# A change to a kernel

A Trainium2 kernel in raw Bass. Each change is traced through the code before it is run; then its result is given, and at the end why.

## The inputs

The reference program's inputs, by name, type and shape:

~~~text
L0_attn_x: float32 [4, 1024, 256]
L0_attn_q_w: float32 [256, 256]
L0_attn_k_w: float32 [256, 256]
L0_attn_v_w: float32 [256, 256]
L0_attn_q_b: float32 [256]
L0_attn_k_b: float32 [256]
L0_attn_v_b: float32 [256]
L0_attn_out_w: float32 [256, 256]
L0_attn_out_b: float32 [256]
L0_ffn_ln1_w: float32 [256]
L0_ffn_ln2_w: float32 [256]
L0_ffn_Wq: float32 [256, 256]
L0_ffn_Wk: float32 [256, 256]
L0_ffn_Wv: float32 [256, 256]
L0_ffn_Wo: float32 [256, 256]
L0_ffn_A: float32 [256, 16]
L0_ffn_B: float32 [16, 1024]
L0_ffn_W_in_base: float32 [1024, 256]
L0_ffn_W_up_base: float32 [1024, 256]
L0_ffn_W_down: float32 [256, 1024]
~~~

## The kernel

This version passes the check below. Parts that the changes do not touch are left out, as marked.

~~~python
from contextlib import ExitStack
import numpy as np
import concourse.bass as bass
from concourse import mybir
F32 = mybir.dt.float32
BF16 = mybir.dt.bfloat16
F32R = mybir.dt.float32r
ALU = mybir.AluOpType
ACT = mybir.ActivationFunctionType
AX = mybir.AxisListType
P = 128
B, S, D = 4, 1024, 256
H, HD = 16, 16
F = 1024
R = 16
KC = D // P
FC = F // P
CH = 512
CT = CH // P
HALVES = S // CH
GH = 4
GROUPS = B * H // GH
GD = GH * HD
NG = H // GH
ST = S // P
VW = 32
PARTS = 3
Q_PARTS = [0, 0, 1, 1, 0, 2]
K_PARTS = [0, 1, 0, 1, 2, 0]
SROWS = HD * len(Q_PARTS)
AROWS = SROWS + 2
SETS = 3
# ... lines 33 to 37 left out
AHEAD = 2
LN_EPS, RMS_EPS = 1e-5, 1e-6
MOD_SCALE = 0.1
MASKED = -1e30
class Program:
    def __init__(self, nc, ctx, a, out):
        self.nc, self.ctx, self.a, self.out = nc, ctx, a, out
    def sb(self, name, shape, dt=F32, ctx=None):
        return (ctx or self.ctx).enter_context(self.nc.sbuf_tensor(name, shape, dt))
    def ps(self, name, shape, ctx, dt=F32):
        return ctx.enter_context(self.nc.psum_tensor(name, shape, dt))
    def sem(self, name):
        return self.ctx.enter_context(self.nc.semaphore(name))
def build(nc, a, out):
    with ExitStack() as ctx:
        p = Program(nc, ctx, a, out)
        p.q_scr = [nc.dram_tensor(f"q_scr{n}", (PARTS, B * D, S), BF16, kind="Internal").ap() for n in range(2)]
        p.k_scr = [nc.dram_tensor(f"k_scr{n}", (PARTS, B * D, S), BF16, kind="Internal").ap() for n in range(2)]
        p.v_scr = [nc.dram_tensor(f"v_scr{n}", (GROUPS, S, GH * VW), F32, kind="Internal").ap() for n in range(2)]
        p.att_scr = [nc.dram_tensor(f"att_scr{n}", (GROUPS, S, GD), F32, kind="Internal").ap() for n in range(2)]
        p.u_scr = nc.dram_tensor("u_scr", (B * S, D), F32, kind="Internal").ap()
        p.zT_scr = nc.dram_tensor("zT_scr", (D, B * S), F32, kind="Internal").ap()
        p.ident = p.sb("ident", [P, P])
        p.ident_bf = p.sb("ident_bf", [P, P], BF16)
# ... lines 62 to 72 stand in the diff
                attention(p, 1, causal=True, behind=weights)
            feed_forward(p, weights)
def constants(p):
# ... lines 76 to 87 stand in the diff
            nc.gpsimd.memset(p.ident_bf[:], 0.0).then_inc(zeroed, 1)
            nc.gpsimd.memset(p.causal[:], 0.0).then_inc(zeroed, 1)
# ... lines 90 to 99 left out
def wait_apart(p, eng, sem, value):
    eng.wait_ge(sem, value)
# ... lines 102 to 107 stand in the diff
                     vout[:, :, hg * GH:(hg + 1) * GH, :].rearrange("p t h c -> p t (h c)")).then_inc(stored, 16)
def project_rope(p):
    nc, a = p.nc, p.a
    with ExitStack() as ctx:
        def sb(name, shape, dt=F32):
            return p.sb("r_" + name, shape, dt, ctx)
        def sem(name):
            return p.sem("r_" + name)
        NAMES = ("v", "q", "qr", "k", "kr")
        w = sb("w", [P, len(NAMES), KC, D])
        w_half = [sb(f"w_{n}", [P, len(NAMES), KC, D], F32R) for n in ("hi", "lo")]
# ... lines 119 to 126 left out
        xnT = [[sb(f"xnT_{n}{h}", [P, KC, CH], F32R) for n in ("hi", "lo")] for h in range(2)]
# ... lines 128 to 131 left out
        parts = [sb(f"parts{u}", [P, PARTS, CH], BF16) for u in range(2 * KC)]
        vout = [sb(f"v{h}", [P, CT, H, VW]) for h in range(2)]
# ... lines 134 to 145 stand in the diff
        UB = UC * HALVES
        N_LOADS = 4
        HALF_PAIRS = ((0, 0), (0, 1), (1, 0))
        def chunk(b, h):
            return b * HALVES + h
        def unit(b, h, u):
            return b * UB + (h * UC + u)
# ... lines 153 to 158 left out
        with nc.Block() as block:
            @block.sync
            def _(sp):
                for u in range(UC):
# ... lines 163 to 178 stand in the diff
                    wait_apart(p, sp, vout_free[h], 16 * NG * (B + 1))
            @block.gpsimd
            def _(pool):
# ... lines 182 to 191 left out
                def step(this, turned, normed):
                    for u in range(UC):
                        add(*this, u)
                        if u:
                            last_part(*this, u - 1)
                    last_part(*this, UC - 1)
                for j in range(len(NAMES)):
                    pool.wait_ge(hi_made, j + 1)
# ... lines 200 to 205 stand in the diff
            @block.scalar
            def _(act):
# ... lines 208 to 214 stand in the diff
                def round_turned(b, h):
                    act.wait_ge(t_done, chunk(b, h) + 1 + AHEAD)
# ... lines 217 to 226 left out
                def step(this, turned, normed):
                    if normed:
                        root(*normed)
                    for u in range(UC):
                        if u == 2 and turned:
                            round_turned(*turned)
                        first_part(*this, u)
                        if u:
                            second_part(*this, u - 1)
# ... lines 236 to 242 stand in the diff
                steps(act, step)
            @block.vector
            def _(dve):
# ... lines 246 to 308 left out
                normalize(0, 1)
# ... lines 310 to 316 stand in the diff
            def _(pe):
# ... lines 318 to 325 left out
                def step(this, turned, normed):
# ... lines 327 to 336 left out
                    for u in range(UC):
# ... lines 338 to 341 left out
                        for j in range(2):
                            name = 1 + 2 * (u // KC) + j
                            for kc in range(KC):
                                for i, (wh, xh) in enumerate(HALF_PAIRS):
                                    last = nc.tensor.matmul(pair_ps[u % 2][:, j, :], w_half[wh][:, name, kc, m * P:(m + 1) * P], xnT[h][xh][:, kc, :],
                                                            start=kc == 0 and i == 0, stop=kc == KC - 1 and i == 2)
                        last.then_inc(pair_done, 1)
                pe.sem_inc(t_done, AHEAD)
# ... lines 350 to 366 stand in the diff
        o_sb = sb("o", [P, S])
        rden = sb("rden", [P, ST * GH])
        o_out = sb("oout", [P, ST * GH, HD])
# ... lines 370 to 376 stand in the diff
        o_copied, rden_done, stored = sem("o_copied"), sem("rden_done"), sem("stored")
        LOADS = 2 * len(Q_PARTS) + 1
# ... lines 379 to 385 stand in the diff
        RG = SCORES + 2
# ... lines 387 to 392 left out
        for kt in range(ST):
# ... lines 394 to 418 left out
            return ring[number % 2]
# ... lines 420 to 433 stand in the diff
                        sp.dma_start(qa[s][SROWS + j:SROWS + j + 1, :, :].rearrange("o h (t q) -> o (h t) q", q=P),
                                     neg_max[:, j, :]).then_inc(neg_in, 16)
                def store(g, units_before):
                    wait_apart(p, sp, ring_free, units_before + 1 + AHEAD)
                    sp.dma_start(att_scr[bass.ds(g, 1), :, :].rearrange("o (t p) c -> p (o t) c", p=P),
                                 o_out[:].rearrange("p (t h) c -> p t (h c)", h=GH)).then_inc(stored, 16)
                def body(g, k, more, where):
# ... lines 441 to 467 stand in the diff
                    if heads[0] == 0 and kt >= 2:
                        act.wait_ge(pv_done, ADDS * g + add_no[kt - 2, HALVES - 1] + 1)
# ... lines 470 to 542 left out
            def _(pe):
# ... lines 544 to 576 left out
                def keys_by_queries(g, s, n):
# ... lines 578 to 580 left out
                    for c, lo, hi in banks_of(kt):
# ... lines 582 to 589 stand in the diff
                        last.then_inc(s_full, 1)
# ... lines 591 to 604 left out
                def body(g, k, i, units):
# ... lines 606 to 624 left out
                    steps(g + 1, (k + 1) % SETS, 0, TURN, (g, k), between(False))
# ... lines 626 to 632 stand in the diff
                turn_max(0, SCORES, slot(SCORES), SCORES)
                pe.wait_ge(loaded[1], 16 * LOADS)
# ... lines 635 to 647 left out
def load_attention(sp, scr, b, h, att, loaded):
    for hg in range(NG):
        sp.dma_start(att[:, :, hg * GD:(hg + 1) * GD],
# ... lines 651 to 666 stand in the diff
        u = [sb(f"u{h}", [P, CT, D]) for h in range(2)]
        z = [sb(f"z{h}", [P, CT, D]) for h in range(2)]
        zT = [sb(f"zT{h}", [P, KC, CH]) for h in range(2)]
        stats = [[sb(f"stats{j}{h}", [P, CT, 6]) for h in range(2)] for j in range(2)]
        mv = [[sb(f"mv{j}{h}", [P, CT, 2]) for h in range(2)] for j in range(2)]
        scaled, square = [sb(f"scaled{h}", [P, CT]) for h in range(2)], [sb(f"square{h}", [P, CT]) for h in range(2)]
# ... lines 673 to 675 left out
        parts = [sb(f"parts{k}", [P, PARTS, CH], BF16) for k in range(2 * KC)]
        vout = [sb(f"v{h}", [P, CT, H, VW]) for h in range(2)]
        attT_ps = p.ps("f_attT_ps", [P, KC, CH], ctx)
# ... lines 679 to 686 stand in the diff
# ... lines 687 to 690 left out
        part_done = [sem(f"part{n}_done") for n in range(PARTS)]
        v_done, v_copied = sem("v_done"), sem("v_copied")
        parts_free = [sem(f"parts_free{k}") for k in range(2 * KC)]
        vout_free = [sem(f"vout_free{h}") for h in range(2)]
        u_free = [sem(f"u_free{h}") for h in range(2)]
# ... lines 696 to 702 stand in the diff
            return b * UB + (h * UC + i)
        def steps(eng, step):
# ... lines 705 to 709 left out
        with nc.Block() as block:
            @block.sync
            def _(sp):
                def load(b, h):
                    wait_apart(p, sp, att_turned, chunk(b, h) + 1)
                    load_attention(sp, p.att_scr[0], b, h, att[h], att_in[h])
                def step(b, h, ahead):
                    n = chunk(b, h)
                    if ahead:
                        load(*ahead)
                    wait_apart(p, sp, u_done, CT * (n + 1))
                    sp.dma_start(p.u_scr[bass.ds(n * CH, CH), :].rearrange("(t p) c -> p t c", p=P), u[h][:]).then_inc(u_free[h], 16)
                    wait_apart(p, sp, zT_done, n + 2)
                    sp.dma_start(p.zT_scr[:, bass.ds(n * CH, CH)].rearrange("(k p) t -> p k t", p=P), zT[h][:]).then_inc(zT_free[h], 16)
                    wait_apart(p, sp, v_copied, n + 2)
                    store_v(sp, p.v_scr[1], b, h, vout[h], vout_free[h])
                    for i in range(UC):
                        m = i % KC
                        scr = (p.q_scr if i < KC else p.k_scr)[1]
                        wait_apart(p, sp, part_done[2], unit(b, h, i) + 1 + AHEAD)
                        sp.dma_start(scr[:, bass.ds(b * D + m * P, P), h * CH:(h + 1) * CH].rearrange("a r t -> r a t"),
                                     parts[i][:]).then_inc(parts_free[i], 16)
                for i in range(UC):
                    sp.sem_inc(parts_free[i], 16)
                for h in range(2):
# ... lines 735 to 750 stand in the diff
                    wait_apart(p, sp, vout_free[h], 16 * NG * (B + 1))
                    wait_apart(p, sp, u_free[h], 16 * (B + 1))
                    wait_apart(p, sp, zT_free[h], 16 * (B + 1))
            @block.gpsimd
            def _(pool):
# ... lines 756 to 764 left out
                def step(b, h, norms, front):
                    if norms:
                        residual(*norms)
                    last_parts(b, h, range(UC))
                for h in range(2):
                    nc.gpsimd.memset(vout[h][:], 1.0).then_inc(v_ones, 1)
                pool.sem_inc(part_done[2], AHEAD)
                residual(0, 0)
# ... lines 773 to 782 stand in the diff
# ... lines 783 to 830 left out
            def _(dve):
# ... lines 832 to 892 left out
                dve.sem_inc(v_copied, 1)
# ... lines 894 to 910 stand in the diff
                def turn(ps, src, done):
                    for kc in range(KC):
# ... lines 913 to 930 left out
                def step(b, h, norms, front):
# ... lines 932 to 941 left out
                    for i in range(UC):
# ... lines 943 to 947 left out
                        last.then_inc(unit_done, 1)
                    if front:
# ... lines 950 to 960 stand in the diff
        def sb(name, shape, dt=F32, ctx=lasting):
            return p.sb("g_" + name, shape, dt, ctx)
        self.p = p
        shapes = {"gate": [P, KC, F], "up": [P, KC, F], "down": [P, FC, D], "a": [P, KC, P]}
        self.hi = {n: sb(f"hi_{n}", shape, F32R) for n, shape in shapes.items()}
        self.lo = {n: sb(f"lo_{n}", shape, F32R) for n, shape in shapes.items()}
# ... lines 967 to 977 stand in the diff
        nc, a, whole = self.p.nc, self.p.a, self.whole
        def step(instruction):
            self.steps += 1
            instruction.then_inc(self.stepped, 1)
            pool.wait_ge(self.stepped, self.steps)
# ... lines 983 to 995 left out
        for kc in range(KC):
            step(nc.gpsimd.tensor_scalar(whole[:, kc * P:(kc + 1) * P], self.a[:, kc, :, :].rearrange("p r c -> p (r c)"), self.ln2[:, kc:kc + 1], None, ALU.mult))
        self.split(step, "a", whole[:, 0:KC * P])
        rep, rest, part = whole[:, 0:F], whole[:, F:2 * F], self.b_part
# ... lines 1000 to 1005 left out
        step(nc.gpsimd.tensor_tensor(part[2][:], rest, part[1][:], ALU.subtract))
        for j in range(PARTS):
# ... lines 1008 to 1013 stand in the diff
        step(self.p.nc.gpsimd.tensor_tensor(lo, whole, hi.bitcast(F32), ALU.subtract))
    def products(self, name):
        hi, lo = self.hi[name], self.lo[name]
        return ((hi, 0), (hi, 1), (lo, 0))
def feed_forward(p, w):
    nc = p.nc
    with ExitStack() as ctx:
        def sb(name, shape, dt=F32):
# ... lines 1022 to 1041 stand in the diff
        gate_ps = [p.ps(f"g_gate_ps{j}", [P, CH], ctx) for j in range(2)]
# ... lines 1043 to 1049 stand in the diff
        gate_done, up_done, silu_done, product_done, hi_done, hidden_done = (
            sem(n) for n in ("gate_done", "up_done", "silu_done", "product_done", "hi_done", "hidden_done"))
# ... lines 1052 to 1058 stand in the diff
            return b * HALVES + h
        def chunks(eng, step):
# ... lines 1061 to 1064 left out
            step((B - 1, 1), None)
# ... lines 1066 to 1087 stand in the diff
                for h in range(2):
                    wait_apart(p, sp, result_free[h], 16 * (B + 1))
            @block.gpsimd
# ... lines 1091 to 1104 stand in the diff
                        pool.wait_ge(mn_done, tile + 1 + CT)
                        nc.gpsimd.tensor_tensor(result[h][:, t, :], tile_of(p.x_all, tile), m[:, t, :], ALU.add).then_inc(result_done, 1)
# ... lines 1107 to 1110 left out
            @block.scalar
# ... lines 1112 to 1136 stand in the diff
                            z_hi(*following)
                        gate(*this, f)
                        if f:
                            round_hidden(*this, f - 1)
                        if f == FC - 2 and following:
                            turned(*following)
                    round_hidden(*this, FC - 1)
                    if following:
                        modulate(*following)
# ... lines 1146 to 1152 stand in the diff
                chunks(act, step)
            @block.vector
            def _(dve):
                def modulate(b, h):
# ... lines 1157 to 1167 stand in the diff
                    dve.wait_ge(modh_second, 3 * n + 3)
                    nc.vector.tensor_tensor(parts[Q3, :], modh_rest[Q3, :], modh_mid[Q3, :], ALU.subtract).then_inc(modh_packed, 1)
                def step(this, following):
                    b, h = this
                    c = chunk(b, h)
                    for f in range(FC):
                        n = c * FC + f
# ... lines 1175 to 1184 stand in the diff
                        nc.vector.tensor_tensor(m[:, tiles, :], down_ps[:, tiles, :], u[h][:, tiles, :], ALU.add).then_inc(m_done, 1)
# ... lines 1186 to 1202 left out
            def _(pe):
# ... lines 1204 to 1223 left out
                def step(this, following):
                    b, h = this
                    c = chunk(b, h)
                    for f in range(FC):
# ... lines 1228 to 1231 left out
                        for kc in range(KC):
# ... lines 1233 to 1239 stand in the diff
                    if following:
# ... lines 1241 to 1265 left out
    rows = np.arange(P) % half
# ... lines 1267 to 1273 left out
    for rep, part in enumerate(B_PARTS):
# ... lines 1275 to 1310 left out
~~~

## The check

Each version is built for the chip and then run in the instruction-level simulator with its race detector on. The run must end, and the outputs must be finite and agree with the reference within bounds. A version can fail by a data race, a semaphore race, a deadlock, NaN or inf, wrong values, a read of memory that it has not written, or a refusal by the build. The simulator fills memory that was never written with NaN and refuses most reads of bytes that still belong to an earlier tile. The race detector takes semaphore waits and drains, with what follows from them, as order. Queue order serves between TensorE's matmuls and transposes, except in the row-tile case below; on another engine it does not order a compute instruction's write after an earlier compute instruction's read, whatever the distance. It also counts as data races, when nothing orders them, two engines on one PSUM bank and 32-partition quadrant, reads included; two matmuls from different row tiles of one tiling mode into one bank and quadrant; and two Pool instructions in which different Q7 cores both read or both write the same 16 partitions, the cores being counted from each operand's start partition. A wait on an engine's compute instruction covers its earlier compute instructions. Most reads of SBUF or PSUM bytes last written under another tensor's name are refused, padding included.

## Change 1, to the kernel above

~~~diff
--- before.py
+++ after.py
@@ -62,11 +62,17 @@
         p.causal = p.sb("causal", [P, 2, P], BF16)
         p.eps = p.sb("eps", [P, 2])
         p.x_all = p.sb("x_all", [P, B * ST, D])
+        p.qa = [p.sb(f"q{s}", [P, GH, S], BF16) for s in range(SETS)]
+        p.ka = [p.sb(f"k{s}", [P, GH, S], BF16) for s in range(SETS)]
+        p.va = [p.sb(f"v{s}", [P, ST, GH, VW]) for s in range(SETS)]
+        p.loaded = [[p.sem(f"loaded{n}_{s}") for s in range(SETS)] for n in range(2)]
         p.waits_apart = p.sem("waits_apart")
         constants(p)
         project_rope(p)
-        attention(p, 0, causal=False)
-        project_ffn(p)
+        with ExitStack() as lasting:
+            inputs = ProjectionInputs(p, lasting)
+            attention(p, 0, causal=False, behind=inputs)
+            project_ffn(p, inputs)
         with ExitStack() as lasting:
             with ExitStack() as passing:
                 weights = FfnWeights(p, lasting, passing)
@@ -76,12 +82,16 @@
     nc = p.nc
     x_rows = [(h * CH, (h + 1) * CH) for h in range(HALVES)] + [(b * S, (b + 1) * S) for b in range(1, B)]
     p.x_in = [p.sem(f"x_in{n}") for n in range(len(x_rows))]
+    def load_x(sp, n):
+        lo, hi = x_rows[n]
+        sp.dma_start(p.x_all[:, lo // P:hi // P, :], p.a["x"][lo:hi, :].rearrange("(t p) c -> p t c", p=P)).then_inc(p.x_in[n], 16)
+    p.load_x = load_x
     zeroed, shaped = p.sem("const_zeroed"), p.sem("constants_shaped")
     with nc.Block() as block:
         @block.sync
         def _(sp):
-            for n, (lo, hi) in enumerate(x_rows):
-                sp.dma_start(p.x_all[:, lo // P:hi // P, :], p.a["x"][lo:hi, :].rearrange("(t p) c -> p t c", p=P)).then_inc(p.x_in[n], 16)
+            for n in range(HALVES):
+                load_x(sp, n)
         @block.gpsimd
         def _(pool):
             nc.gpsimd.memset(p.ident[:], 0.0).then_inc(zeroed, 1)
@@ -102,6 +112,13 @@
     eng.sem_inc(p.waits_apart, 1)
 def rows_in(w):
     return w.rearrange("(k p) n -> p k n", p=P)
+def load_group(p, sp, layer, g, s):
+    rows = bass.ds(g * GD, GD)
+    for j in range(len(Q_PARTS)):
+        for t, scr, part in ((p.qa[s], p.q_scr[layer], Q_PARTS[j]), (p.ka[s], p.k_scr[layer], K_PARTS[j])):
+            sp.dma_start(t[j * HD:(j + 1) * HD, :, :], scr[part, rows, :].rearrange("(h d) t -> d h t", d=HD)).then_inc(p.loaded[layer][s], 16)
+    sp.dma_start(p.va[s][:].rearrange("p t h c -> p t (h c)"),
+                 p.v_scr[layer][bass.ds(g, 1), :, :].rearrange("o (t p) c -> p (o t) c", p=P)).then_inc(p.loaded[layer][s], 16)
 def store_v(sp, scr, b, h, vout, stored):
     for hg in range(NG):
         sp.dma_start(scr[bass.ds(b * NG + hg, 1), h * CH:(h + 1) * CH, :].rearrange("o (t p) c -> p (o t) c", p=P),
@@ -134,12 +151,13 @@
         t_ps = p.ps("r_t_ps", [P, KC, CH], ctx)
         pair_ps = [p.ps(f"r_pair_ps{u}", [P, 2, CH], ctx) for u in range(2)]
         v_ps = p.ps("r_v_ps", [P, CT, D], ctx)
-        w_in, hi_made, lo_made = sem("w_in"), sem("w_hi_made"), sem("w_lo_made")
+        w_in, tables_in, hi_made, lo_made = sem("w_in"), sem("tables_in"), sem("w_hi_made"), sem("w_lo_made")
         stats_done, mv_done, sd_done, rstd_done, xn_done = (sem(n) for n in ("stats_done", "mv_done", "sd_done", "rstd_done", "xn_done"))
         t_done, hi_done, lo_done, pair_done = sem("t_done"), sem("hi_done"), sem("lo_done"), sem("pair_done")
         cos_done, sin_done, sum_done, rest_done = sem("cos_done"), sem("sin_done"), sem("sum_done"), sem("rest_done")
         part_done = [sem(f"part{n}_done") for n in range(PARTS)]
         v_done, v_copied, v_ones = sem("v_done"), sem("v_copied"), sem("v_ones")
+        ones_set = sem("ones_set")
         parts_free = [sem(f"parts_free{u}") for u in range(2 * KC)]
         vout_free = [sem(f"vout_free{h}") for h in range(2)]
         UC = 2 * KC
@@ -163,16 +181,28 @@
                     sp.sem_inc(parts_free[u], 16)
                 for h in range(HALVES):
                     sp.sem_inc(vout_free[h], 16 * NG)
-                with sp.Fori(0, B) as b:
+                sp.wait_ge(w_in, 16 * len(NAMES))
+                for n in range(HALVES, len(p.x_in)):
+                    p.load_x(sp, n)
+                def store(b, h):
+                    wait_apart(p, sp, v_copied, chunk(b, h) + 2)
+                    store_v(sp, p.v_scr[0], b, h, vout[h], vout_free[h])
+                    for u in range(UC):
+                        m = u % KC
+                        scr = (p.q_scr if u < KC else p.k_scr)[0]
+                        wait_apart(p, sp, part_done[2], unit(b, h, u) + 1 + AHEAD)
+                        sp.dma_start(scr[:, bass.ds(b * D + m * P, P), h * CH:(h + 1) * CH].rearrange("a r t -> r a t"),
+                                     parts[u][:]).then_inc(parts_free[u], 16)
+                with sp.Fori(0, B - 1) as b:
                     for h in range(HALVES):
-                        wait_apart(p, sp, v_copied, chunk(b, h) + 2)
-                        store_v(sp, p.v_scr[0], b, h, vout[h], vout_free[h])
-                        for u in range(UC):
-                            m = u % KC
-                            scr = (p.q_scr if u < KC else p.k_scr)[0]
-                            wait_apart(p, sp, part_done[2], unit(b, h, u) + 1 + AHEAD)
-                            sp.dma_start(scr[:, bass.ds(b * D + m * P, P), h * CH:(h + 1) * CH].rearrange("a r t -> r a t"),
-                                         parts[u][:]).then_inc(parts_free[u], 16)
+                        store(b, h)
+                for u in range(UC):
+                    sp.wait_ge(parts_free[u], 16 * (HALVES + 1))
+                for h in range(HALVES):
+                    sp.wait_ge(vout_free[h], 16 * NG * 2)
+                for h in range(HALVES):
+                    load_group(p, sp, 0, h, h)
+                    store(B - 1, h)
                 for u in range(UC):
                     wait_apart(p, sp, parts_free[u], 16 * (B * HALVES + 1))
                 for h in range(HALVES):
@@ -200,6 +230,10 @@
                     nc.gpsimd.tensor_tensor(w_half[1][:, j, :, :], w[:, j, :, :], w_half[0][:, j, :, :].bitcast(F32), ALU.subtract).then_inc(lo_made, 1)
                 for h in range(2):
                     nc.gpsimd.memset(vout[h][:], 1.0).then_inc(v_ones, 1)
+                pool.wait_ge(v_ones, 2)
+                for s in range(SETS):
+                    nc.gpsimd.memset(p.ka[s][SROWS:AROWS, :, :], 1.0).then_inc(ones_set, 1)
+                    pool.wait_ge(ones_set, s + 1)
                 pool.sem_inc(sum_done, AHEAD)
                 pool.sem_inc(part_done[2], AHEAD)
                 steps(pool, step)
@@ -208,7 +242,7 @@
                 for j, n in enumerate(NAMES):
                     act.dma_start(w[:, j, :, :], rows_in(a["w_" + n])).then_inc(w_in, 16)
                 for t, n in ((bias, "qk_bias"), (vbias, "v_bias"), (cos, "cos"), (sin, "sin")):
-                    act.dma_start(t[:], a[n]).then_inc(w_in, 16)
+                    act.dma_start(t[:], a[n]).then_inc(tables_in, 16)
                 def root(b, h):
                     act.wait_ge(mv_done, CT * (chunk(b, h) + 1))
                     nc.scalar.activation(sd[h][:], mv[h][:, :, 1], ACT.Sqrt, bias=p.eps[:, 0:1]).then_inc(sd_done, 1)
@@ -236,7 +270,7 @@
                     second_part(*this, UC - 1)
                 root(0, 0)
                 root(0, 1)
-                act.wait_ge(w_in, 16 * (N_LOADS + len(NAMES)))
+                act.wait_ge(w_in, 16 * len(NAMES))
                 for j in range(len(NAMES)):
                     nc.scalar.copy(w_half[0][:, j, :, :], w[:, j, :, :]).then_inc(hi_made, 1)
                 round_turned(0, 0)
@@ -310,7 +344,7 @@
                 rest_turned(0, 0)
                 for load in range(2, len(p.x_in)):
                     dve.wait_ge(p.x_in[load], 16)
-                dve.wait_ge(w_in, 16 * (N_LOADS + len(NAMES)))
+                dve.wait_ge(tables_in, 16 * N_LOADS)
                 dve.wait_ge(v_ones, 2)
                 steps(dve, step)
             @block.tensor
@@ -350,17 +384,14 @@
                 turn(0, 0)
                 pe.wait_ge(lo_made, len(NAMES))
                 steps(pe, step)
-def attention(p, layer, causal, behind=None):
+def attention(p, layer, causal, behind):
     nc = p.nc
-    q_scr, k_scr, v_scr, att_scr = p.q_scr[layer], p.k_scr[layer], p.v_scr[layer], p.att_scr[layer]
+    qa, ka, va, loaded, att_scr = p.qa, p.ka, p.va, p.loaded[layer], p.att_scr[layer]
     with ExitStack() as ctx:
         def sb(name, shape, dt=F32):
             return p.sb(f"a{layer}_" + name, shape, dt, ctx)
         def sem(name):
             return p.sem(f"a{layer}_" + name)
-        qa = [sb(f"q{s}", [AROWS, GH, S], BF16) for s in range(SETS)]
-        ka = [sb(f"k{s}", [AROWS, GH, S], BF16) for s in range(SETS)]
-        va = [sb(f"v{s}", [P, ST, GH, VW]) for s in range(SETS)]
         probs = [sb(f"p{j}", [P, GH, S]) for j in range(2)]
         row_max = [sb(f"rmax{s}", [P, GH, ST]) for s in range(SETS)]
         neg_max = sb("negmax", [GH * ST, 2, P], BF16)
@@ -370,7 +401,6 @@
         ring = [p.ps(f"a{layer}_ring{j}", [P, S], ctx) for j in range(2)]
         s_ps = [p.ps(f"a{layer}_s{j}", [P, CH], ctx) for j in range(2)]
         o_ps = p.ps(f"a{layer}_o_ps", [P, S], ctx)
-        loaded, ones_set = [sem(f"loaded{s}") for s in range(SETS)], sem("ones_set")
         ring_full, ring_free = sem("ring_full"), sem("ring_free")
         neg_hi_done, neg_in = sem("neg_hi_done"), sem("neg_in")
         s_full, exp_done, pv_done = sem("s_full"), sem("exp_done"), sem("pv_done")
@@ -379,7 +409,7 @@
         STEPS = ST * GH
         TURN = 2 * GH
         SCORES = GH * ST
-        LEAD = 12 if causal else 6
+        LEAD = 16 if causal else 6
         SCORED_AT = STEPS - LEAD
         MAX_AT = SCORED_AT + (2 if causal else 0)
         OUT_AT = GH + 2
@@ -420,14 +450,6 @@
         with nc.Block() as block:
             @block.sync
             def _(sp):
-                def load(g, s):
-                    rows = bass.ds(g * GD, GD)
-                    for j in range(len(Q_PARTS)):
-                        for t, scr, part in ((qa[s], q_scr, Q_PARTS[j]), (ka[s], k_scr, K_PARTS[j])):
-                            sp.dma_start(t[j * HD:(j + 1) * HD, :, :],
-                                         scr[part, rows, :].rearrange("(h d) t -> d h t", d=HD)).then_inc(loaded[s], 16)
-                    sp.dma_start(va[s][:].rearrange("p t h c -> p t (h c)"),
-                                 v_scr[bass.ds(g, 1), :, :].rearrange("o (t p) c -> p (o t) c", p=P)).then_inc(loaded[s], 16)
                 def place_max(units_before, s):
                     wait_apart(p, sp, ring_free, units_before + 1 + AHEAD)
                     for j in range(2):
@@ -441,27 +463,25 @@
                     place_max(START + g * RG + where["max", 0], (k + 1) % SETS)
                     if more:
                         wait_apart(p, sp, pv_done, ADDS * (g + 1))
-                        load(g + SETS, k)
+                        load_group(p, sp, layer, g + SETS, k)
                     store(g, START + g * RG + where["out", 0])
                 sp.sem_inc(stored, 16)
                 sp.sem_inc(neg_in, 32)
-                for g in range(SETS):
-                    load(g, g)
+                for g in range(HALVES, SETS):
+                    load_group(p, sp, layer, g, g)
                 place_max(SCORES, 0)
                 with sp.Fori(0, (GROUPS - SETS) // SETS) as i:
                     for k in range(SETS):
                         body(i * SETS + k, k, True, place)
                 for g in range((GROUPS - SETS) // SETS * SETS, GROUPS - 1):
                     body(g, g % SETS, g + SETS < GROUPS, last_place if g == GROUPS - 2 else place)
+                sp.wait_ge(stored, 16 * (NG + 1))
+                behind.load_first(sp)
                 store(GROUPS - 1, END)
                 sp.wait_ge(stored, 16 * (GROUPS + 1))
             @block.gpsimd
             def _(pool):
-                for s in range(SETS):
-                    nc.gpsimd.memset(ka[s][SROWS:AROWS, :, :], 1.0).then_inc(ones_set, 1)
-                    pool.wait_ge(ones_set, s + 1)
-                if behind:
-                    behind.prepare(pool)
+                behind.prepare(pool)
             @block.scalar
             def _(act):
                 def exps(g, kt, before=None, heads=range(GH)):
@@ -582,8 +602,8 @@
                         m = exp_no[kt, h, c]
                         pe.wait_ge(exp_done, EXPS * g + m + 1)
                         diagonal = causal and lo == kt * P
-                        last = nc.tensor.matmul(s_ps[m % 2][:, lo - c * CH:hi - c * CH], ka[s][:, h, kt * P:(kt + 1) * P],
-                                                qa[s][:, h, lo:hi], start=True, stop=not diagonal)
+                        last = nc.tensor.matmul(s_ps[m % 2][:, lo - c * CH:hi - c * CH], ka[s][0:AROWS, h, kt * P:(kt + 1) * P],
+                                                qa[s][0:AROWS, h, lo:hi], start=True, stop=not diagonal)
                         if diagonal:
                             last = nc.tensor.matmul(s_ps[m % 2][:, lo - c * CH:lo - c * CH + P], p.ident_bf[:], p.causal[:, 1, :],
                                                     start=False, stop=True)
@@ -626,7 +646,6 @@
                 def first_between(n):
                     u = n + LEAD
                     score(1, u, SCORES + 1 + u, slot(SCORES + 1 + u))
-                pe.wait_ge(ones_set, SETS)
                 pe.wait_ge(loaded[0], 16 * LOADS)
                 for u in range(SCORES):
                     score(0, u, u, slot(u))
@@ -651,16 +670,41 @@
                      scr[bass.ds(b * NG + hg, 1), h * CH:(h + 1) * CH, :].rearrange("o (t p) c -> p (o t) c", p=P)).then_inc(loaded, 16)
 def tile_of(x, n):
     return x[:, bass.ds(n, 1), :].rearrange("p o c -> p (o c)")
-def project_ffn(p):
-    nc, a = p.nc, p.a
+class ProjectionInputs:
+    def __init__(self, p, lasting):
+        def sb(name, shape):
+            return p.sb("f_" + name, shape, F32, lasting)
+        self.p = p
+        self.w = {n: sb(f"w_{n}", [P, KC, D]) for n in ("out", "q2", "k2", "v2")}
+        self.ln1, self.obias = sb("ln1", [P, KC]), sb("obias", [P, D])
+        self.att = [sb(f"att{h}", [P, CT, D]) for h in range(2)]
+        self.att_in = [p.sem(f"f_att_in{h}") for h in range(2)]
+        self.loaded, self.scaled = p.sem("f_w_loaded"), p.sem("f_w_scaled")
+    def prepare(self, pool):
+        nc, a = self.p.nc, self.p.a
+        for n, t in self.w.items():
+            pool.dma_start(t[:], rows_in(a["w_" + n])).then_inc(self.loaded, 16)
+        pool.dma_start(self.ln1[:], a["ln1"]).then_inc(self.loaded, 16)
+        pool.dma_start(self.obias[:], a["out_bias"]).then_inc(self.loaded, 16)
+        pool.wait_ge(self.loaded, 16 * 6)
+        done = 0
+        for name in ("q2", "k2", "v2"):
+            for kc in range(KC):
+                t = self.w[name][:, kc, :]
+                nc.gpsimd.tensor_scalar(t, t, self.ln1[:, kc:kc + 1], None, ALU.mult).then_inc(self.scaled, 1)
+                done += 1
+                pool.wait_ge(self.scaled, done)
+    def load_first(self, sp):
+        for h in range(HALVES):
+            load_attention(sp, self.p.att_scr[0], 0, h, self.att[h], self.att_in[h])
+def project_ffn(p, inputs):
+    nc = p.nc
     with ExitStack() as ctx:
         def sb(name, shape, dt=F32):
             return p.sb("f_" + name, shape, dt, ctx)
         def sem(name):
             return p.sem("f_" + name)
-        w = {n: sb(f"w_{n}", [P, KC, D]) for n in ("out", "q2", "k2", "v2")}
-        ln1, obias = sb("ln1", [P, KC]), sb("obias", [P, D])
-        att = [sb(f"att{h}", [P, CT, D]) for h in range(2)]
+        w, obias, att, att_in = inputs.w, inputs.obias, inputs.att, inputs.att_in
         attT = [sb(f"attT{h}", [P, KC, CH]) for h in range(2)]
         y = [sb(f"y{h}", [P, CT, D]) for h in range(2)]
         yn = [sb(f"yn{h}", [P, CT, D]) for h in range(2)]
@@ -679,8 +723,7 @@
         zT_ps = p.ps("f_zT_ps", [P, KC, CH], ctx)
         row_ps = p.ps("f_row_ps", [P, CT, D], ctx)
         unit_ps = [p.ps(f"f_unit_ps{k}", [P, CH], ctx) for k in range(2)]
-        w_in, w_scaled, v_ones = sem("w_in"), sem("w_scaled"), sem("v_ones")
-        att_in = [sem(f"att_in{h}") for h in range(2)]
+        v_ones = sem("v_ones")
         att_turned, attT_done, z_turned, zT_done = sem("att_turned"), sem("attT_done"), sem("z_turned"), sem("zT_done")
         yps_done, y_done, yn_done, x1_done = sem("yps_done"), sem("y_done"), sem("yn_done"), sem("x1_done")
         stats_done, mv_done = [sem(f"stats_done{j}") for j in range(2)], [sem(f"mv_done{j}") for j in range(2)]
@@ -696,7 +739,6 @@
         zT_free = [sem(f"zT_free{h}") for h in range(2)]
         UC = 2 * KC
         UB = UC * HALVES
-        N_LOADS = 6
         def chunk(b, h):
             return b * HALVES + h
         def unit(b, h, i):
@@ -735,16 +777,19 @@
                     sp.sem_inc(u_free[h], 16)
                     sp.sem_inc(zT_free[h], 16)
                     sp.sem_inc(vout_free[h], 16 * NG)
-                for h in range(HALVES):
-                    load_attention(sp, p.att_scr[0], 0, h, att[h], att_in[h])
                 load(1, 0)
                 with sp.Fori(0, B - 2) as b:
                     step(b, 0, (b + 1, 1))
                     step(b, 1, (b + 2, 0))
                 step(B - 2, 0, (B - 1, 1))
                 step(B - 2, 1, None)
-                step(B - 1, 0, None)
-                step(B - 1, 1, None)
+                for i in range(UC):
+                    sp.wait_ge(parts_free[i], 16 * (HALVES + 1))
+                for h in range(HALVES):
+                    sp.wait_ge(vout_free[h], 16 * NG * 2)
+                for h in range(HALVES):
+                    load_group(p, sp, 1, h, h)
+                    step(B - 1, h, None)
                 for i in range(UC):
                     wait_apart(p, sp, parts_free[i], 16 * (B * HALVES + 1))
                 for h in range(2):
@@ -773,10 +818,6 @@
                 steps(pool, step)
             @block.scalar
             def _(act):
-                for n in ("out", "q2", "k2", "v2"):
-                    act.dma_start(w[n][:], rows_in(a["w_" + n])).then_inc(w_in, 16)
-                act.dma_start(ln1[:], a["ln1"]).then_inc(w_in, 16)
-                act.dma_start(obias[:], a["out_bias"]).then_inc(w_in, 16)
                 def root(b, h, j):
                     if j < 2:
                         act.wait_ge(mv_done[j], CT * (chunk(b, h) + 1))
@@ -894,17 +935,13 @@
                 dve.sem_inc(yn_done, CT * AHEAD)
                 dve.sem_inc(y_done, 1)
                 dve.sem_inc(rest_done, AHEAD)
-                dve.wait_ge(v_ones, 2)
-                dve.wait_ge(w_in, 16 * N_LOADS)
-                for name in ("q2", "k2", "v2"):
-                    for kc in range(KC):
-                        nc.vector.tensor_scalar(w[name][:, kc, :], w[name][:, kc, :], ln1[:, kc:kc + 1], None, ALU.mult).then_inc(w_scaled, 1)
                 for h in range(HALVES):
                     take_y(0, h)
                 norm_y(0, 0)
                 moments(0, 0, 1, lambda tile, t: tile_of(p.x_all, tile), x1_done)
                 norm_x1(0, 0)
                 invert(0, 0, 2)
+                dve.wait_ge(v_ones, 2)
                 steps(dve, step)
             @block.tensor
             def _(pe):
@@ -950,11 +987,9 @@
                         project_out(*front, n + 2)
                 pe.sem_inc(att_turned, AHEAD)
                 pe.sem_inc(z_turned, AHEAD)
-                pe.wait_ge(w_in, 16 * N_LOADS)
                 for h in range(HALVES):
                     turn_att(0, h)
                     project_out(0, h, 1)
-                pe.wait_ge(w_scaled, 3 * KC)
                 steps(pe, step)
 class FfnWeights:
     def __init__(self, p, lasting, passing):
@@ -967,11 +1002,15 @@
         self.o = sb("w_o", [P, KC, D])
         self.a = sb("a_rep", [P, KC, REPS, R])
         self.b = sb("b_parts", [P, F], BF16)
+        self.att = [sb("att0", [P, CT, D])[:]]
+        self.zT = [sb("zT0", [P, KC, CH])[:]]
+        self.u = []
+        self.chunk_in, self.u_in = ([p.sem(f"g_{n}_in{h}") for h in range(2)] for n in ("chunk", "u"))
         self.ln2 = sb("ln2", [P, KC], F32, passing)
         self.a_in = sb("a_in", [P, KC, R], F32, passing)
         self.masks = sb("masks", [P, PARTS], F32, passing)
         self.whole = sb("whole", [P, KC * F], F32, passing)
-        self.b_part = [sb(f"b_part{j}", [P, F], BF16, passing) for j in range(PARTS)]
+        self.b_part = [sb(f"b_part{j}", [P, F], BF16, passing) for j in range(PARTS - 1)] + [self.b]
         self.loaded, self.stepped = p.sem("g_w_loaded"), p.sem("g_w_stepped")
         self.steps = 0
     def prepare(self, pool):
@@ -1008,6 +1047,15 @@
             step(nc.gpsimd.tensor_scalar(part[j][:], part[j][:], self.masks[:, j:j + 1], None, ALU.mult))
         step(nc.gpsimd.tensor_tensor(part[0][:], part[0][:], part[1][:], ALU.add))
         step(nc.gpsimd.tensor_tensor(self.b[:], part[0][:], part[2][:], ALU.add))
+    def load_first(self, sp):
+        self.load_chunk(sp, 0, 0)
+    def load_chunk(self, eng, b, h):
+        p, n = self.p, b * HALVES + h
+        load_attention(eng, p.att_scr[1], b, h, self.att[h], self.chunk_in[h])
+        eng.dma_start(self.zT[h], p.zT_scr[:, bass.ds(n * CH, CH)].rearrange("(k p) t -> p k t", p=P)).then_inc(self.chunk_in[h], 16)
+    def load_residual(self, eng, b, h):
+        p, n = self.p, b * HALVES + h
+        eng.dma_start(self.u[h], p.u_scr[bass.ds(n * CH, CH), :].rearrange("(t p) c -> p t c", p=P)).then_inc(self.u_in[h], 16)
     def split(self, step, name, whole):
         hi, lo = (t[name][:].rearrange("p k n -> p (k n)") for t in (self.hi, self.lo))
         step(self.p.nc.gpsimd.tensor_copy(hi, whole))
@@ -1022,20 +1070,24 @@
             return p.sb("g_" + name, shape, dt, ctx)
         def sem(name):
             return p.sem("g_" + name)
-        woa = sb("woa", [P, KC, P])
-        att = [sb(f"att{h}", [P, CT, D]) for h in range(2)]
-        attT = sb("attT", [P, KC, CH])
-        whole_zT = [sb(f"zT{h}", [P, KC, CH]) for h in range(2)]
+        q_set, k_set = ([t[:].bitcast(F32) for t in sets] for sets in (p.qa, p.ka))
+        v_set = [t[:].rearrange("p t h c -> p (t h c)") for t in p.va]
+        def tokens(t):
+            return t.rearrange("p a (b c) -> p (a b) c", c=D)
+        silu, product = [q_set[0][:, j, :] for j in range(2)], [q_set[0][:, 2 + j, :] for j in range(2)]
+        mod, modh, modh_rest = (k_set[0][:, j, :] for j in range(3))
+        result = [tokens(q_set[1])[:, h * CT:(h + 1) * CT, :] for h in range(2)]
+        w.u = [tokens(k_set[1])[:, h * CT:(h + 1) * CT, :] for h in range(2)]
+        m = tokens(q_set[2])[:, 0:CT, :]
+        w.att.append(tokens(q_set[2])[:, CT:2 * CT, :])
+        attT = k_set[2][:, 0:KC, :]
+        w.zT.append(k_set[2][:, KC:2 * KC, :])
+        woa = v_set[0][:, 0:KC * P].rearrange("p (k n) -> p k n", k=KC)
+        modh_parts = [v_set[1 + h][:, 0:CH // 2].bitcast(BF16) for h in range(2)]
+        modh_mid = v_set[1][:, CH // 2:CH].bitcast(BF16)
+        att, whole_zT, u, chunk_in = w.att, w.zT, w.u, w.chunk_in
         zT = [[sb(f"zT_{n}{h}", [P, KC, CH], F32R) for n in ("hi", "lo")] for h in range(2)]
-        u = [sb(f"u{h}", [P, CT, D]) for h in range(2)]
-        mod, modh, modh_rest = sb("mod", [P, CH]), sb("modh", [P, CH]), sb("modh_rest", [P, CH])
-        modh_parts = [sb(f"modh_parts{h}", [P, CH], BF16) for h in range(2)]
-        modh_mid = sb("modh_mid", [P, CH], BF16)
-        silu = [sb(f"silu{j}", [P, CH]) for j in range(2)]
-        product = [sb(f"product{j}", [P, CH]) for j in range(2)]
         hidden = [sb(f"hidden_{n}", [P, FC, CH], F32R) for n in ("hi", "lo")]
-        m = sb("m", [P, CT, D])
-        result = [sb(f"result{h}", [P, CT, D]) for h in range(2)]
         stats, mv = sb("stats", [P, CT, 6]), sb("mv", [P, CT, 2])
         sd, rstd = sb("sd", [P, CT]), sb("rstd", [P, CT])
         t_ps = p.ps("g_t_ps", [P, KC, CH], ctx)
@@ -1043,7 +1095,6 @@
         up_ps = [p.ps(f"g_up_ps{j}", [P, CH], ctx) for j in range(2)]
         down_ps = p.ps("g_down_ps", [P, CT, D], ctx)
         woa_made, woa_done = sem("woa_made"), sem("woa_done")
-        chunk_in = [sem(f"chunk_in{h}") for h in range(2)]
         t_done, attT_done, low_done, mod_done, modh_done = (sem(n) for n in ("t_done", "attT_done", "low_done", "mod_done", "modh_done"))
         modh_first, modh_second, modh_packed = sem("modh_first"), sem("modh_second"), sem("modh_packed")
         z_hi_done, z_lo_done = sem("z_hi_done"), sem("z_lo_done")
@@ -1052,7 +1103,7 @@
         down_done, m_done, stats_done, mv_done, sd_done, rstd_done, mn_done, result_done = (
             sem(n) for n in ("down_done", "m_done", "stats_done", "mv_done", "sd_done", "rstd_done", "mn_done", "result_done"))
         result_free = [sem(f"result_free{h}") for h in range(2)]
-        C_LOADS = NG + 2
+        C_LOADS = NG + 1
         BANKS, BT = 2, CT // 2
         Z_AT = FC // 2
         def chunk(b, h):
@@ -1066,22 +1117,19 @@
         with nc.Block() as block:
             @block.sync
             def _(sp):
-                def load(b, h):
-                    n = chunk(b, h)
-                    load_attention(sp, p.att_scr[1], b, h, att[h], chunk_in[h])
-                    sp.dma_start(whole_zT[h][:], p.zT_scr[:, bass.ds(n * CH, CH)].rearrange("(k p) t -> p k t", p=P)).then_inc(chunk_in[h], 16)
-                    sp.dma_start(u[h][:], p.u_scr[bass.ds(n * CH, CH), :].rearrange("(t p) c -> p t c", p=P)).then_inc(chunk_in[h], 16)
                 def store(b, h):
                     wait_apart(p, sp, result_done, CT * (chunk(b, h) + 2))
-                    sp.dma_start(p.out[bass.ds(chunk(b, h) * CH, CH), :].rearrange("(t p) c -> p t c", p=P), result[h][:]).then_inc(result_free[h], 16)
+                    sp.dma_start(p.out[bass.ds(chunk(b, h) * CH, CH), :].rearrange("(t p) c -> p t c", p=P), result[h]).then_inc(result_free[h], 16)
                 for h in range(2):
                     sp.sem_inc(result_free[h], 16)
-                load(0, 0)
-                load(0, 1)
+                w.load_chunk(sp, 0, 1)
+                for h in range(HALVES):
+                    w.load_residual(sp, 0, h)
                 with sp.Fori(0, B - 1) as b:
                     for h in range(HALVES):
                         wait_apart(p, sp, m_done, BANKS * (chunk(b, h) + 1))
-                        load(b + 1, h)
+                        w.load_chunk(sp, b + 1, h)
+                        w.load_residual(sp, b + 1, h)
                         store(b, h)
                 store(B - 1, 0)
                 store(B - 1, 1)
@@ -1091,14 +1139,14 @@
             def _(pool):
                 def z_lo(b, h):
                     pool.wait_ge(z_hi_done, chunk(b, h) + 1)
-                    nc.gpsimd.tensor_tensor(zT[h][1][:], whole_zT[h][:], zT[h][0][:].bitcast(F32), ALU.subtract).then_inc(z_lo_done, 1)
+                    nc.gpsimd.tensor_tensor(zT[h][1][:], whole_zT[h], zT[h][0][:].bitcast(F32), ALU.subtract).then_inc(z_lo_done, 1)
                 def step(this, following):
                     b, h = this
                     for f in range(FC):
                         if f == Z_AT and following:
                             z_lo(*following)
                         pool.wait_ge(hi_done, chunk(b, h) * FC + f + 1)
-                        nc.gpsimd.tensor_tensor(hidden[1][:, f, :], product[f % 2][:], hidden[0][:, f, :].bitcast(F32), ALU.subtract).then_inc(hidden_done, 1)
+                        nc.gpsimd.tensor_tensor(hidden[1][:, f, :], product[f % 2], hidden[0][:, f, :].bitcast(F32), ALU.subtract).then_inc(hidden_done, 1)
                     pool.wait_ge(result_free[h], 16 * (b + 1))
                     for t in range(CT):
                         tile = chunk(b, h) * CT + t
@@ -1112,25 +1160,25 @@
             def _(act):
                 def z_hi(b, h):
                     act.wait_ge(chunk_in[h], 16 * C_LOADS * (b + 1))
-                    nc.scalar.copy(zT[h][0][:], whole_zT[h][:]).then_inc(z_hi_done, 1)
+                    nc.scalar.copy(zT[h][0][:], whole_zT[h]).then_inc(z_hi_done, 1)
                 def gate(b, h, f):
                     n = chunk(b, h) * FC + f
                     act.wait_ge(gate_done, n + 1)
                     act.wait_ge(product_done, n + 1)
-                    nc.scalar.activation(silu[f % 2][:], gate_ps[f % 2][:], ACT.Silu).then_inc(silu_done, 1)
+                    nc.scalar.activation(silu[f % 2], gate_ps[f % 2][:], ACT.Silu).then_inc(silu_done, 1)
                 def round_hidden(b, h, f):
                     n = chunk(b, h)
                     act.wait_ge(product_done, n * FC + f + 1 + AHEAD)
                     if f == 0:
                         act.wait_ge(down_done, BANKS * (n + 1))
-                    nc.scalar.copy(hidden[0][:, f, :], product[f % 2][:]).then_inc(hi_done, 1)
+                    nc.scalar.copy(hidden[0][:, f, :], product[f % 2]).then_inc(hi_done, 1)
                 def turned(b, h):
                     act.wait_ge(t_done, chunk(b, h) + 1)
-                    nc.scalar.copy(attT[:], t_ps[:]).then_inc(attT_done, 1)
+                    nc.scalar.copy(attT, t_ps[:]).then_inc(attT_done, 1)
                 def modulate(b, h):
                     act.wait_ge(low_done, chunk(b, h) + 1)
                     act.wait_ge(modh_done, chunk(b, h) + 1)
-                    nc.scalar.activation(mod[:], t_ps[:, 0, :], ACT.Tanh).then_inc(mod_done, 1)
+                    nc.scalar.activation(mod, t_ps[:, 0, :], ACT.Tanh).then_inc(mod_done, 1)
                 def step(this, following):
                     for f in range(FC):
                         if f == Z_AT and following:
@@ -1146,7 +1194,7 @@
                     act.wait_ge(mv_done, CT * (chunk(*this) + 1))
                     nc.scalar.activation(sd[:], mv[:, :, 1], ACT.Sqrt, bias=p.eps[:, 0:1]).then_inc(sd_done, 1)
                 act.wait_ge(woa_made, 1)
-                nc.scalar.copy(woa[:], t_ps[:, :, 0:P]).then_inc(woa_done, 1)
+                nc.scalar.copy(woa, t_ps[:, :, 0:P]).then_inc(woa_done, 1)
                 turned(0, 0)
                 z_hi(0, 0)
                 modulate(0, 0)
@@ -1157,11 +1205,11 @@
                     n = chunk(b, h)
                     parts = modh_parts[h]
                     dve.wait_ge(mod_done, n + 1)
-                    nc.vector.scalar_tensor_tensor(modh[:], mod[:], MOD_SCALE, t_ps[:, 1, :], ALU.mult, ALU.mult).then_inc(modh_done, 1)
+                    nc.vector.scalar_tensor_tensor(modh, mod, MOD_SCALE, t_ps[:, 1, :], ALU.mult, ALU.mult).then_inc(modh_done, 1)
                     dve.wait_ge(modh_done, n + 2)
-                    nc.vector.tensor_copy(parts[:], modh[:]).then_inc(modh_first, 1)
+                    nc.vector.tensor_copy(parts, modh).then_inc(modh_first, 1)
                     dve.wait_ge(modh_first, n + 1)
-                    nc.vector.tensor_tensor(modh_rest[:], modh[:], parts[:], ALU.subtract).then_inc(modh_second, 1)
+                    nc.vector.tensor_tensor(modh_rest, modh, parts, ALU.subtract).then_inc(modh_second, 1)
                     dve.wait_ge(modh_second, 3 * n + 1)
                     nc.vector.tensor_copy(modh_mid[Q3, :], modh_rest[Q3, :]).then_inc(modh_second, 1)
                     nc.vector.tensor_copy(parts[Q1, :], modh_rest[Q1, :]).then_inc(modh_second, 1)
@@ -1175,10 +1223,11 @@
                         dve.wait_ge(up_done, n + 1)
                         dve.wait_ge(silu_done, n + 1)
                         dve.wait_ge(hidden_done, n + 1)
-                        nc.vector.tensor_tensor(product[f % 2][:], silu[f % 2][:], up_ps[f % 2][:], ALU.mult).then_inc(product_done, 1)
+                        nc.vector.tensor_tensor(product[f % 2], silu[f % 2], up_ps[f % 2][:], ALU.mult).then_inc(product_done, 1)
                     if following:
                         modulate(*following)
                     dve.wait_ge(result_done, CT * (c + 1))
+                    dve.wait_ge(w.u_in[h], 16 * (b + 1))
                     for j in range(BANKS):
                         tiles = slice(j * BT, (j + 1) * BT)
                         dve.wait_ge(down_done, BANKS * (c + 1) + j + 1)
@@ -1233,7 +1282,7 @@
                             three(gate_ps[f % 2][:], "gate", cols, zT[h], kc == 0, False, kc)
                         if f == 0:
                             pe.wait_ge(modh_packed, c + 1)
-                        nc.tensor.matmul(gate_ps[f % 2][:], w.b[:, cols], modh_parts[h][:], start=False, stop=True).then_inc(gate_done, 1)
+                        nc.tensor.matmul(gate_ps[f % 2][:], w.b[:, cols], modh_parts[h], start=False, stop=True).then_inc(gate_done, 1)
                         for kc in range(KC):
                             last = three(up_ps[f % 2][:], "up", cols, zT[h], kc == 0, kc == KC - 1, kc)
                         last.then_inc(up_done, 1)
~~~

### Trace

**Step 1, the hunks in order.**
- build: `p.qa`, `p.ka`, `p.va` and `p.loaded` become program-wide; `ProjectionInputs` spans attention 0 and project_ffn.
- constants: only x loads 0 and 1; `p.load_x` is kept for later.
- `load_group`: the old attention `load`, now a shared function.
- project_rope: `tables_in` splits off `w_in`; SP loads the rest of x, peels the last batch and loads groups 0 and 1; Pool sets the ones rows.
- attention: uses the shared sets, LEAD 16 when causal, slices `0:AROWS`, calls `behind.load_first`, drops the ones wait.
- project_ffn: weights, scaling and first att loads move out; layer 1 groups 0 and 1 each load before one half of the last batch.
- FfnWeights: `att0`, `zT0`, `chunk_in`, `u_in`; the third `b_part` is `self.b`.
- feed_forward: scratch becomes views of the sets; u gets its own semaphore; C_LOADS = NG + 1.

**Step 2, space in attention 1.** Is it over about 208 KiB?
- Lasting constants: 512 + 256 + 512 + 8 + 32,768 = 34,056.
- Sets: 3 × (8,192 + 8,192 + 4,096) = 61,440, sum 95,496.
- Attention: probs 32,768, row_max 384, neg_max 512, o 4,096, rden 128, o_out 2,048, sum 39,936.
- FfnWeights lasting: 2 × 25,600 + 2,048 + 1,024 + 2,048 + 4,096 + 4,096 = 64,512.
- Passing: 8 + 128 + 12 + 8,192 + 4,096 = 12,436.
- Total 212,380, with about 450 bytes left. Rounding the three smallest tensors to 32 bytes adds 68. With a third own `b_part` it would be 214,428. The Trainium skill's SBUF page gives about 208 KiB after the DMA scratch, so this fits narrowly.

**Step 3, space elsewhere.**
- feed_forward: 95,496 + 64,512 + zT 16,384 + hidden 32,768 + 160 = 209,320, under about 208 KiB.
- project_ffn: the printed tensors come to about 191,300, with three lines left out.
- project_rope: about 171,300 printed, twelve lines left out. Neither total can be formed.

**Step 4, `b_part[2]` aliasing `self.b`.** The last step is `tensor_tensor(self.b[:], part[0][:], part[2][:], ALU.add)`, elementwise in place at the same partitions. Each printed Pool step waits on `stepped`. The only printed other write of `self.b` is this one, so nothing is lost.

**Step 5, w_in and tables_in.** ACT now waits for 80 on `w_in`, which only the five weight DMAs raise. Does anyone read cos, sin or a bias unguarded? DVE waits `tables_in, 16 * N_LOADS` = 64 before `steps`. Pool's `add` and ACT's part functions have bodies left out; the semaphores `cos_done`, `sin_done`, `sum_done` suggest they follow DVE's work. SP waits `w_in` 80 and then issues x loads 2 to 4, for which DVE waits. The weight DMAs depend on nothing, so there is no cycle.

**Step 6, early group loads in project_rope.** `load_group(p, sp, 0, h, h)` reads groups 0 and 1, all of batch 0. `parts_free[u]` starts at 16; batch 0 adds 32, so 16·3 = 48 means both halves. Could batch 1's increments fill that count? SP issues the next store after `part_done[2]` for that unit, and `parts[u]` cannot be refilled until the former store has freed it (the producers' wait is left out, but that is the purpose of `parts_free`). `vout_free[h]` starts at 64 and batch 0 adds four DMAs, giving 128 = 16·NG·2. Remaining writes go to batch 3's rows. Destination rows 0–95 differ from the ones rows. The peeled `store(3, h)` keeps the counts: final 16·9 and 16·NG·5.

**Step 7, ones rows on Pool.** The memset starts at partition 96, so core 0 there writes partitions that core 6 wrote in `vout`. `pool.wait_ge(v_ones, 2)` precedes it, and each memset is followed by `ones_set, s + 1`; the steps follow the last wait. Attention 1 no longer rewrites the ones, but printed loads touch only rows 0–95 and `place_max` writes rows of qa, not ka. The removed PE wait is covered by Pool's own wait before the block ends.

**Step 8, unwritten partitions 98–127.** The tensors now have 128 partitions. The main matmul takes `0:AROWS`. The scoring body is left out; it runs before the max rows exist, so in the passing version it could not have used all 98 rows of qa without reading unwritten bytes; a full slice there is therefore excluded.

**Step 9, LEAD 16.** SCORED_AT = 16, MAX_AT = 18, OUT_AT = 6, TURN = 8. `first_between(n)` scores u = n + 16, so n = 0..7 covers 16..23 and the leading 16 go first. During steps 16–31 of g the scores of g+2 use set (g+2)%3, whose load SP issues in body g−1 after `pv_done, ADDS * g`, before `store(g - 1)`. PE does not block that wait by itself. `row_max` also has three sets. The placement table is left out; the printed constants remain ordered.

**Step 10, load_first.** `stored` starts at 16; the wait for 80 covers stores 0–3, batch 0. Stores cannot overlap, since `o_out` is one buffer guarded by `stored`. The reads miss group 15's rows. SP issues this after store 14 and then store 15, so it cannot wait on itself. Layer 0 raises `att_in[h]` by 64 per half as before; layer 1 raises `chunk_in[0]` by 80 = 16·C_LOADS.

**Step 11, ProjectionInputs.prepare.** Six Pool DMAs give 96, waited for. Six in-place multiplies each wait on `scaled`. The waits removed from PE and DVE fall after the block boundary. DVE's `v_ones` wait still precedes `steps`, where vout is written.

**Step 12, project_ffn early loads.** Batches 0–2 have been stored; 48 and 128 again mean batch 0 complete. Sets 0 and 1 were last read in attention 0's block. Layer 1 then starts at group 2.

**Step 13, feed_forward views.** `bitcast(F32)` gives [128, 4, 512]; `tokens` gives [128, 8, 256].
- q0: silu 0–1, product 2–3. k0: mod, modh, rest. q1: result. k1: u. q2: m 0–3, att1 4–7. k2: attT 0–1, zT1 2–3.
- v0: woa 0–255. v1: parts 0–255 and mid 256–511. v2: parts 0–255.

No pair overlaps, and every start partition is 0 or as before. First reads follow: silu and product by their engines, u by `dve.wait_ge(w.u_in[h], 16 * (b + 1))`, att1 and zT1 by `chunk_in[1]` at 80. Reloads of both wait `m_done` of the same chunk, after u's read. `load_chunk(0, 1)` writes q2 and k2 after attention's block. How `bitcast` scales a sliced pattern is builder behaviour not shown.

**Step 14, weighing.** No fault was found. The riskiest new access is the load of layer groups 0 and 1 while later batches are still stored; `sp.wait_ge(parts_free[u], 16 * (HALVES + 1))` closes it. Next come the roughly 450 bytes of margin, the unformable space totals and the hidden placement of LEAD. The forecast is that it passes.

Verdict before the run: it passes the check (chance of passing: 75 in 100).

### Result

The version passed the check.

## Why change 1 passed

A near version failed with a semaphore race:

~~~text
SemaphoreRace: SP (I-98) waits for semaphore $114 r_w_in >= 80, which can be met by Activation (I-457) (incremented it to 16), Activation (I-458) (incremented it to 32), Activation (I-459) (incremented it to 48), Activation (I-460) (incremented it to 64), Activation (I-461) (incremented it to 80) and also by Activation (I-461) (incremented it to 80), Activation (I-462) (incremented it to 96), Activation (I-463) (incremented it to 112), Activation (I-464) (incremented it to 128), Activation (I-465) (incremented it to 144): on hardware the wait may pass after either.
~~~

From that version to this one (the hunks that bear on the fault; 6 others are left out):

~~~diff
--- before.py
+++ after.py
@@ -152,5 +152,5 @@
         pair_ps = [p.ps(f"r_pair_ps{u}", [P, 2, CH], ctx) for u in range(2)]
         v_ps = p.ps("r_v_ps", [P, CT, D], ctx)
-        w_in, hi_made, lo_made = sem("w_in"), sem("w_hi_made"), sem("w_lo_made")
+        w_in, tables_in, hi_made, lo_made = sem("w_in"), sem("tables_in"), sem("w_hi_made"), sem("w_lo_made")
         stats_done, mv_done, sd_done, rstd_done, xn_done = (sem(n) for n in ("stats_done", "mv_done", "sd_done", "rstd_done", "xn_done"))
         t_done, hi_done, lo_done, pair_done = sem("t_done"), sem("hi_done"), sem("lo_done"), sem("pair_done")
@@ -242,5 +243,5 @@
                     act.dma_start(w[:, j, :, :], rows_in(a["w_" + n])).then_inc(w_in, 16)
                 for t, n in ((bias, "qk_bias"), (vbias, "v_bias"), (cos, "cos"), (sin, "sin")):
-                    act.dma_start(t[:], a[n]).then_inc(w_in, 16)
+                    act.dma_start(t[:], a[n]).then_inc(tables_in, 16)
                 def root(b, h):
                     act.wait_ge(mv_done, CT * (chunk(b, h) + 1))
@@ -270,5 +271,5 @@
                 root(0, 0)
                 root(0, 1)
-                act.wait_ge(w_in, 16 * (N_LOADS + len(NAMES)))
+                act.wait_ge(w_in, 16 * len(NAMES))
                 for j in range(len(NAMES)):
                     nc.scalar.copy(w_half[0][:, j, :, :], w[:, j, :, :]).then_inc(hi_made, 1)
@@ -344,5 +345,5 @@
                 for load in range(2, len(p.x_in)):
                     dve.wait_ge(p.x_in[load], 16)
-                dve.wait_ge(w_in, 16 * (N_LOADS + len(NAMES)))
+                dve.wait_ge(tables_in, 16 * N_LOADS)
                 dve.wait_ge(v_ones, 2)
                 steps(dve, step)
~~~

The easiest place to break was the new SP wait in `project_rope`: `sp.wait_ge(w_in, 16 * len(NAMES))`, value 80. It has one meaning here because exactly the five weight loads raise `w_in`. In this version the four loads of `bias`, `vbias`, `cos` and `sin` end in `.then_inc(tables_in, 16)`, so 80 is the semaphore's full count. ACT waits for the same 80, and DVE waits for `tables_in, 16 * N_LOADS` = 64.

In the near version all nine loads raised `w_in`, up to 144. Its message says SP (I-98) at 80 can be met by Activation I-457 to I-461, and also by I-461 to I-465. ACT and DVE waited for all 144, so only SP's partial count was ambiguous.

The deciding rule is the one behind the message: an increment that a wait on DMA increments did not count races with it when it is ordered neither after the wait nor after the DMA increments that the wait counted. The Trainium skill's DMA page supplies the ground: DMAs from one issuing engine need not complete in issue order, and two in flight on one semaphore can fill each other's count.

In the printed code that SP wait stands before the later `p.load_x` calls and SP's stores and group loads, none of which reads `w`. Passing early would likely change only timing there (not run).

On a chip. No chip run of this version is shown, and a pass in the simulator leaves that open.

The trace in hindsight. The forecast was right. Step 5 decided it: `w_in` is one "which only the five weight DMAs raise", so 80 is the whole count. Step 14 ranked another wait as riskiest, though that wait also held.

Step 12 is false in "Batches 0–2 have been stored": their stores have been issued, but the waits for 48 and 128 establish landing for batch 0 only, which is all that groups 0 and 1 need. Step 6 is false in the same way in "Remaining writes go to batch 3's rows": that holds for the stores still to be issued, while an earlier store, of batch 2 for instance, may still be in flight, to rows that groups 0 and 1 do not read.

The byte totals recount: 212,380 in attention 1, about 450 left; 209,320 in feed_forward.

Steps 5, 6, 8 and 9 leaned on left-out lines: Pool's `add` and ACT's part functions, the refill guard of `parts`, the scoring slice and the LEAD placement. The result settles these for the checker, as it does the space totals and `bitcast`.

To carry over. When a change adds a wait for some of the DMAs that raise a semaphore, check that every increment it does not count is ordered after the wait or after the increments it counts; otherwise add that order or give the wanted DMAs a semaphore of their own.
